# A change to a kernel

A Trainium2 kernel in raw Bass. Each change is traced through the code before it is run; then its result is given, and at the end why.

## The inputs

From the reference program:

~~~python
kernel_name = 'mk_perceiver_d2_seqx_r4_9baca3'
~~~

The reference program's inputs, by name, type and shape:

~~~text
x: float32 [1, 128, 256]
ctx_1024: float32 [1, 12544, 256]
mask_BxSxS2_bf1: bool [1, 128, 12544]
L0_xattn_Wq: float32 [256, 256]
L0_xattn_Wkv: float32 [256, 512]
L0_xattn_Wo: float32 [256, 256]
L0_attn_Wq: float32 [256, 768]
L0_attn_Wk: float32 [256, 768]
L0_attn_Wv: float32 [256, 1536]
L0_attn_Wg: float32 [256, 1536]
L0_attn_Wo: float32 [1536, 256]
L0_attn_conv_q: float32 [768, 4]
L0_attn_conv_k: float32 [768, 4]
L0_attn_conv_v: float32 [1536, 4]
L0_attn_Wgk: float32 [256, 12]
L0_attn_Wb: float32 [256, 12]
L0_attn_b_b: float32 [12]
L0_attn_A_log: float32 [12]
L0_attn_dt_bias: float32 [12]
L0_attn_g_norm_weight: float32 [128]
L0_ffn_router_w: float32 [8, 256]
L0_ffn_router_b: float32 [8]
L0_ffn_expert_w: float32 [8, 256, 256]
L0_ffn_expert_b: float32 [8, 256]
L1_xattn_Wq: float32 [256, 256]
L1_xattn_bq: float32 [256]
L1_xattn_Wk: float32 [256, 256]
L1_xattn_bk: float32 [256]
L1_xattn_Wv: float32 [256, 256]
L1_xattn_bv: float32 [256]
L1_attn_Wqkv: float32 [768, 256]
L1_attn_Wout: float32 [256, 256]
L1_attn_Wgate: float32 [256, 256]
L1_attn_bgate: float32 [256]
L1_attn_decay_param: float32 [16]
L1_ffn_Wg: float32 [256, 8]
L1_ffn_bg: float32 [8]
L1_ffn_We: float32 [8, 256, 256]
L1_ffn_be: float32 [8, 256]
~~~

## The kernel

This version passes the check below. Parts that the changes do not touch are left out, as marked.

~~~python
from contextlib import ExitStack
import concourse.bass as bass
from concourse import mybir
F32 = mybir.dt.float32
BF16 = mybir.dt.bfloat16
U8 = mybir.dt.uint8
ALU = mybir.AluOpType
ACT = mybir.ActivationFunctionType
AX = mybir.AxisListType
P = 128
D = 256
DC = D // P
M = 12544
CT = 7
CH = CT * P
HT = (4, 3)
HW = (HT[0] * P, HT[1] * P)
HO = (0, HW[0])
HCH = CH // 2
NCH = M // CH
# ... lines 21 to 23 left out
TWO_ONES = 1.0 + 127.0 / 65536.0
H0, D0 = 4, 64
S0 = D0 ** -0.5
H1, D1 = 16, 16
S1 = D1 ** -0.5
# ... lines 29 to 31 left out
NJ = len(K_TERM)
KROWS = NJ * D1
KONES = KROWS + 3
VW = H1 * (D1 + 1) + D1 - 1
NH, DK, DV = 12, 64, 128
KB = NH * DK // P
VB = NH * DV // P
CB = 2 * KB + VB
TAPS = 4
GH = 4
NG = NH // GH
# ... lines 43 to 46 left out
def build(nc, a, out):
# ... lines 48 to 50 left out
    def S(name):
        if name not in sems:
            sems[name] = nc.alloc_semaphore(name)
        return sems[name]
# ... lines 55 to 73 left out
    def sb(st, name, shape, dt=F32):
        return st.enter_context(nc.sbuf_tensor(name, shape, dt))
# ... lines 76 to 81 left out
    with ctx:
        psum = ctx.enter_context(nc.psum_tensor("bank", [P, 8, 512], F32))
        bank = [psum[:, i, :] for i in range(8)]
        bankb = [b.bitcast(BF16) for b in bank]
        keep = ctx.enter_context(ExitStack())
        xres = sb(keep, "xres", [P, D])
        ident = sb(keep, "ident", [P, P])
        identb = sb(keep, "identb", [P, P], BF16)
        onesb = sb(keep, "onesb", [P, P], BF16)
        tri = sb(keep, "tri", [P, P])
        below = sb(keep, "below", [P, P])
        mhalf = sb(keep, "mhalf", [P, NH])
        level = sb(keep, "level", [P, len(LEVELS) - 1, P])
        half = sb(keep, "half", [P, 2])
        stats = sb(keep, "stats", [P, 6])
        mv = sb(keep, "mv", [P, 2])
        rstd = sb(keep, "rstd", [P, 1])
        xn = sb(keep, "xn", [P, D])
        hT = sb(keep, "hT", [P, DC, P])
# ... lines 101 to 109 left out
            pool.wait_ge(S(tag + "_var"), 1)
            pool.tensor_scalar(rstd[:], mv[:, 1:2], LN_EPS, None, ALU.add).then_inc(S(tag + "_rstd"), 1)
            pool.wait_ge(S(tag + "_rstd"), nth(tag + "_rstd"))
            pool.tensor_tensor(rstd[:], rstd[:], mhalf[:, 0:1], ALU.pow).then_inc(S(tag + "_rstd"), 1)
            pool.wait_ge(S(tag + "_rstd"), nth(tag + "_rstd"))
        def ln_pe(pe, tag, b):
            pe.wait_ge(S(tag + "_xn"), 1)
            for k in range(DC):
                ins = pe.transpose(bank[b][:, k * P:(k + 1) * P], xn[:, k * P:(k + 1) * P], ident[:])
            ins.then_inc(S(tag + "_xnT"), 1)
        def spin(pe, b, n):
            for _ in range(n):
                pe.matmul(bank[b][:, 0:P], ident[:], ident[:], start=True, stop=True)
        def ln_act(act, tag, b):
            act.wait_ge(S(tag + "_xnT"), 1)
            act.copy(hT[:].rearrange("p k t -> p (k t)"), bank[b][:, 0:D]).then_inc(S(tag + "_hT"), 1)
        WTq = sb(keep, "WTq", [P, DC, D])
        b1 = sb(keep, "b1", [P, 2, DC])
        ew = sb(keep, "ew", [P, E * DC, D])
        rwmoe0 = sb(keep, "rwmoe0", [E, D])
        SQ = 32
        QC = D * SQ // P
        HG = HCH // SQ
        Wv01 = sb(keep, "Wv01", [P, DC, 2, D])
        ctxT0 = sb(keep, "ctxT0", [P, DC, CH])
        ctxA = sb(keep, "ctxA", [P, CH // SQ, QC])
        ctxL = ctxA[:].rearrange("p g c -> p (g c)").rearrange("p (i m) -> p i m", i=DC)
# ... lines 137 to 152 stand in the diff
            if part == 0:
                get(Wc[:, :, 0:KB * P], wcols(a["L0_attn_Wq"]))
                get(Wc[:, :, KB * P:2 * KB * P], wcols(a["L0_attn_Wk"]))
            elif part == 1:
                get(Wc[:, :, 2 * KB * P:], wcols(a["L0_attn_Wv"]))
            elif part == 2:
                get(Wg[:], wcols(a["L0_attn_Wg"]))
            elif part == 3:
                get(Wo[:], wcols(a["L0_attn_Wo"], NH))
            elif part == 4:
                get(Wgb[:, :, 0:NH], wcols(a["L0_attn_Wgk"]))
                get(Wgb[:, :, NH:], wcols(a["L0_attn_Wb"]))
            elif part == 5:
                get(convw[:, 0:KB], wcols(a["L0_attn_conv_q"], KB))
                get(convw[:, KB:2 * KB], wcols(a["L0_attn_conv_k"], KB))
                get(convw[:, 2 * KB:], wcols(a["L0_attn_conv_v"], VB))
            elif part == 6:
                get(gbias[:, 0:NH], a["L0_attn_dt_bias"].partition_broadcast(P))
                get(gbias[:, NH:], a["L0_attn_b_b"].partition_broadcast(P))
                get(nA[:], a["L0_attn_A_log"].partition_broadcast(P))
                get(gnw[:], a["L0_attn_g_norm_weight"].partition_broadcast(P))
        GW_LOADS = 14
        WEIGHT_PARTS = 7
        xa = ExitStack()
        Wo0 = sb(xa, "Wo0", [P, DC, D])
        run0 = sb(xa, "run0", [P, 2, H0])
        acc0 = sb(xa, "acc0", [P, H0, D0 + 1])
# ... lines 180 to 203 left out
        v1s = vpair[:, 0:2 * CT * VW].rearrange("p (s t w) -> p s t w", s=2, t=CT)
        ctxM = vpair[:, CT * VW:CT * VW + DC * CH].rearrange("p (i m) -> p i m", i=DC)
        kf = sb(l0, "kf", [P, 2, HW[0]])
        kt3 = [sb(l0, f"kt3{half}", [P, 3, DC, HW[half]], BF16) for half in range(2)]
        raw1 = v0[:, 1].rearrange("p t h d -> p (t h d)")[:, 0:3 * DC * D].rearrange("p (w c d) -> p w c d", w=3, c=DC)
        kscr = [nc.dram_tensor(f"kscr{half}", (NCH, NJ, P, DC, HW[half]), BF16).ap() for half in range(2)]
# ... lines 210 to 213 left out
        NQ = P // SQ
# ... lines 215 to 230 left out
        def load_quarters(eng, tile, m, name):
            rows = m.rearrange("(i t) d -> t i d", t=SQ)
            for j in range(P // SQ):
                eng.dma_start(tile[j * SQ:(j + 1) * SQ], rows[:, :, j * QC:(j + 1) * QC]).then_inc(S(name), 16)
        def load_context(eng, c, s):
            for half in range(2):
                load_quarters(eng, ctx0[s][:, half * HG:(half + 1) * HG], ctx_rows[bass.ds(c * CH + half * HCH, HCH), :],
                              f"ctx0_{s}_{half}")
# ... lines 239 to 246 left out
        def turn_context(dve, k, c, s, n):
            half, i = k // 2, k % 2
            if i == 0:
                dve.wait_ge(S(f"ctx0_{s}_{half}"), 64 * n + 64)
# ... lines 251 to 258 left out
            groups = slice(half * HG, (half + 1) * HG)
# ... lines 260 to 263 left out
        def load_permuted(sp, tile, m, name):
            rows = input_rows(m)
            for j in range(P // SQ):
                sp.dma_start(tile[j * SQ:(j + 1) * SQ], rows[j]).then_inc(S(name), 16)
# ... lines 268 to 284 left out
        def value_ends(pool, s):
            v = v1s[:, s]
            pool.memset(v[:, :, 0:H1 * (D1 + 1)].rearrange("p t (h d) -> p t h d", h=H1)[:, :, :, D1],
                        1.0).then_inc(S("v1_ones"), 1)
            pool.memset(v[:, :, H1 * (D1 + 1):], 0.0).then_inc(S("v1_ones"), 1)
# ... lines 290 to 325 left out
        with nc.Block(no_gpsimd_drain=True) as block:
            @block.gpsimd
            def _(pool):
# ... lines 329 to 363 left out
                def parts(c, k):
                    half, b = k // 2, k % 2
                    kh, f = kt3[half], kf[:, k % 2, 0:HW[half]]
                    pool.wait_ge(S("kvread0"), kv_done(f"J{k}", c))
                    if b == 0:
                        if some(48 * c):
                            pool.wait_ge(S(f"kscr{half}"), 48 * c)
# ... lines 371 to 384 left out
            def _(sp):
# ... lines 386 to 393 left out
                def store_keys(c, half):
                    sp.wait_ge(S("k31"), 4 * c + 2 * half + 2)
                    for j, n in K_RUNS:
                        sp.dma_start(kscr[half][c, j:j + n].rearrange("k p b m -> p k (b m)"),
                                     kt3[half][:, 0:n].rearrange("p k b m -> p k (b m)")).then_inc(S(f"kscr{half}"), 16)
# ... lines 399 to 409 left out
                for b in range(DC):
                    sp.dma_start(b1[:, 1, b:b + 1],
                                 a["L1_xattn_bk"][b * P:(b + 1) * P].rearrange("(h d one) -> d h one", d=D1, one=1),
# ... lines 413 to 427 left out
                for half in range(2):
                    sp.wait_ge(S(f"kscr{half}"), 48 * NCH)
                    sp.wait_ge(S(f"vscr_{half}"), 16 * ((LATE + 1 - half) // 2))
            @block.tensor
            def _(pe):
# ... lines 433 to 437 left out
                def side(op, c, s, n):
# ... lines 439 to 456 left out
                    elif op[0] == "J":
# ... lines 458 to 463 left out
                        for i in range(DC):
                            ins = pe.matmul(bank[kv_bank(op, s)][:, 0:HW[half]], WTk[:, i, b * P:(b + 1) * P],
                                            turned_context(c)[:, i, HO[half]:HO[half] + HW[half]], start=(i == 0), stop=(i == DC - 1))
                        ins.then_inc(S("kv0"), 1)
                    elif op[0] == "S":
# ... lines 469 to 474 left out
                        r = slice(h % 2 * D0, (h % 2 + 1) * D0)
# ... lines 476 to 545 left out
            def _(dve):
                first_vector(dve)
                def side(op, c, s, n):
# ... lines 549 to 566 left out
                    elif op[0] == "W":
                        dve.wait_ge(S("raw1_in"), 144)
                        quarters = raw1.rearrange("p w c (i d) -> p w (c i) d", d=QC)
                        for i in range(DC):
                            for b in range(DC):
                                dve.transpose(WTk[:, i, b * P:(b + 1) * P].rearrange("p (d h) -> p h d", d=D1),
# ... lines 573 to 603 left out
                def turn_exps(c, s, op):
# ... lines 605 to 610 left out
                    rows = sc0[i * SQ:(i + 1) * SQ, s].rearrange("q h (t u m) -> q u h t m", t=CT, u=NQ)
                    dve.transpose(pT0[j * SQ:(j + 1) * SQ, :, :, i * SQ:(i + 1) * SQ].rearrange("m t h q -> m h t q"),
                                  rows[:, j]).then_inc(S("turn0"), 1)
# ... lines 614 to 641 left out
            def _(act):
                first_scalar(act)
                def side(op, c, s, n):
# ... lines 645 to 655 left out
                    elif op[0] == "J":
# ... lines 657 to 662 left out
                        act.activation(kf[:, k % 2, 0:HW[half]], bank[kv_bank(op, s)][:, 0:HW[half]], ACT.Identity,
                                       bias=b1[:, 1, b:b + 1]).then_inc(S("kvread0"), 1)
                    elif op[0] == "V":
# ... lines 666 to 678 left out
                        act.copy(v1s[:, s, k, 0:H1 * (D1 + 1)].rearrange("p (h d) -> p h d", h=H1)[:, :, 0:D1],
                                 bank[kv_bank(op, s)][:, D:2 * D].rearrange("p (h d) -> p h d", h=H1)
# ... lines 681 to 686 left out
                def exps(c, s, half, h):
                    cols = slice(half * HCH, (half + 1) * HCH)
                    act.wait_ge(S("neg0"), c + 1)
                    act.activation(sc0[:, s, h, cols], sc0[:, s, h, cols], ACT.Exp, bias=neg0[:, h:h + 1],
# ... lines 691 to 721 left out
        xpad = sb(gd, "xpad", [P, 2 * KB, P + TAPS - 1])
        cv = sb(gd, "cv", [P, CB, P])
        vp = vpair[:].rearrange("p (k s b t) -> p k s b t", k=TAPS, s=2, b=GH)
# ... lines 725 to 735 left out
        sg = sb(gd, "sg", [P, NH, DV])
# ... lines 737 to 740 left out
        sq = sb(gd, "sq", [P, CB // 2, P])
        AT = sb(gd, "AT", [P, NH, P])
        X = sb(gd, "X", [P, NH, P])
        U = sb(gd, "U", [P, NH, P])
        Z = sb(gd, "Z", [P, NH, P])
        vt = sb(gd, "vt", [P, NH, DV])
        w = sq
        at = sb(gd, "at", [P, NH, P])
        oh = R
        oT = Ek
        GROUPS = ((KB, 4), (KB + 4, 2), (0, 4), (4, 2), (2 * KB, 4), (2 * KB + 4, 4), (2 * KB + 8, 4))
        GBANK = (0, 1, 2, 3, 6, 5, 6)
        PARTS = (0, 0, 2, 3, 5, 7, 9)
        DB, ZB, XB, SIDE = (4, 5, 6), (7, 0, 1), (4, 2, 3), (5, 6, 5)
        KP = (0, 0, 3)
        EBANK = (5, 6, 5, 6, 4, 2, 3, 4)
        EFREED = {2: 1, 3: 2, 7: 5}
        NL = len(LEVELS) - 2
        HALF = P // 2
        def hb(g):
            return slice(g * GH, (g + 1) * GH)
        def b4(i):
            return bank[i][:].rearrange("p (h t) -> p h t", h=GH)
        def two(i, g):
            return psum[:, i:i + 2, g % 2 * D:(g % 2 + 1) * D].rearrange("p e (j t) -> p e j t", t=P)
        MIDBANK = ((5, 0), (4, 0), (4, D), (5, 0), (7, 0), (7, D), (6, 0))
# ... lines 767 to 773 stand in the diff
                sp.dma_start(ew[:], a["L0_ffn_expert_w"].rearrange("e (c p) d -> p (e c) d", p=P)).then_inc(S("ew0_in"), 16)
                sp.dma_start(rwmoe0[:], a["L0_ffn_router_w"]).then_inc(S("moe0rw_in"), 16)
                sp.wait_ge(S("v1mid"), CT)
# ... lines 777 to 782 stand in the diff
                dve.wait_ge(S("o0step"), nth("o0step"))
                dve.tensor_tensor(rd0[:], acc0[:, :, D0], fl0[:], ALU.mult).then_inc(S("o0step"), 1)
                dve.wait_ge(S("o0step"), nth("o0step"))
                dve.reciprocal(rd0[:], rd0[:]).then_inc(S("o0step"), 1)
                dve.wait_ge(S("o0step"), nth("o0step"))
                dve.tensor_tensor(rd0[:], rd0[:], fl0[:], ALU.mult).then_inc(S("o0step"), 1)
                dve.wait_ge(S("o0step"), nth("o0step"))
                o3 = o0[:].rearrange("p (h d) -> p h d", h=H0)
                dve.tensor_tensor(o3, acc0[:, :, 0:D0], bc(rd0[:], 2, [P, H0, D0]), ALU.mult).then_inc(S("o0"), 1)
                dve.wait_ge(S("o0"), nth("o0"))
                dve.wait_ge(S("x1_psum"), 1)
                dve.tensor_tensor(xres[:], xres[:], bank[6][:, 0:D], ALU.add).then_inc(S("x1"), 1)
                dve.wait_ge(S("x1"), nth("x1"))
                ln_dve(dve, "ln1")
                dve.wait_ge(S("gates_psum"), 1)
                dve.tensor_tensor(gz[:], bank[7][:, 0:2 * NH], gbias[:], ALU.add).then_inc(S("gstep"), 1)
                dve.wait_ge(S("gstep"), nth("gstep"))
                dve.tensor_scalar(gp[:], gz[:, 0:NH], -1.0, None, ALU.mult).then_inc(S("gstep"), 1)
                dve.wait_ge(S("gstep"), nth("gstep"))
                dve.tensor_tensor(ge[:, 0:NH], gz[:, 0:NH], gp[:], ALU.min).then_inc(S("gstep"), 1)
                dve.wait_ge(S("gstep"), nth("gstep"))
                dve.tensor_scalar(ge[:, NH:], gz[:, NH:], -1.0, None, ALU.mult).then_inc(S("ge_in"), 1)
                dve.wait_ge(S("ge_in"), nth("ge_in"))
                dve.tensor_scalar(gp[:], gz[:, 0:NH], 0.0, None, ALU.max).then_inc(S("gstep"), 1)
                dve.wait_ge(S("gstep"), nth("gstep"))
                dve.wait_ge(S("ge"), 1)
                dve.tensor_scalar(ge[:], ge[:], 1.0, None, ALU.add).then_inc(S("ge1"), 1)
# ... lines 810 to 819 left out
                for g in range(2):
                    b0, n = GROUPS[g]
                    dve.wait_ge(S("tap"), g + 1)
                    for j in range(TAPS - 1):
# ... lines 824 to 827 left out
                        if j == TAPS - 2:
# ... lines 829 to 840 left out
                for g in range(NG):
# ... lines 842 to 845 left out
                    dve.tensor_tensor(U[:, hb(g)], AT[:, hb(g)], bc(level[:, 0], 1, [P, GH, P]), ALU.mult).then_inc(S("Ustep"), 1)
                    dve.wait_ge(S("Ustep"), g + 1)
                    dve.tensor_tensor(U[:, hb(g)], U[:, hb(g)], bc(ident[:], 1, [P, GH, P]), ALU.add).then_inc(S("U1"), 1)
                    dve.wait_ge(S("U1"), g + 1)
                    dve.transpose(X[:, hb(g)], U[:, hb(g)]).then_inc(S("X1"), 1)
                def values_rows(g):
                    dve.wait_ge(S("vT"), g + 1)
                    dve.tensor_tensor(vt[:, hb(g)], b4(SIDE[g]), bc(rk[:, hb(g)], 2, [P, GH, P]), ALU.mult).then_inc(S("vt"), 1)
# ... lines 854 to 856 left out
                for n in range(1, NL + 1):
                    for g in range(NG):
                        if n > 1:
                            dve.wait_ge(S("X"), NG * (n - 2) + g + 1)
                            dve.transpose(U[:, hb(g)], X[:, hb(g)]).then_inc(S("U"), 1)
                        dve.wait_ge(S("Zmm"), NG * (n - 1) + g + 1)
                        dve.tensor_tensor(Z[:, hb(g)], b4(ZB[g]), bc(level[:, n], 1, [P, GH, P]), ALU.mult).then_inc(S("Z"), 1)
                    if n == 4:
                        dve.wait_ge(S("n2q"), 1)
                        dve.tensor_scalar(tq[:], bank[SIDE[0]][:, 0:NH], 1e-6, DV * LN_EPS * DK, ALU.add, ALU.mult).then_inc(S("tq"), 1)
                    if n == NL:
                        query_rows(2)
                    for g in range(NG):
                        dve.wait_ge(S("XZ"), NG * (n - 1) + g + 1)
# ... lines 871 to 874 left out
                        else:
                            dve.wait_ge(S("U"), NG * (NL - 2) + g + 1)
# ... lines 877 to 882 left out
                for g in range(NG):
                    values_rows(g)
                for g in range(NG):
# ... lines 886 to 890 left out
                def normalised(g):
                    dve.wait_ge(S("og"), g + 1)
                    dve.wait_ge(S("rms"), g + 1)
                    dve.tensor_tensor(oh[:, hb(g)], oh[:, hb(g)], bc(ss[:, hb(g)], 2, [P, GH, DV]), ALU.mult).then_inc(S("on"), 1)
                for g in range(NG):
# ... lines 896 to 899 left out
                    dve.tensor_tensor(oh[:, hb(g)], b4(XB[g]), sg[:, hb(g)], ALU.mult).then_inc(S("og"), 1)
                    if g:
                        normalised(g - 1)
                normalised(NG - 1)
                dve.wait_ge(S("x2_psum"), 1)
                dve.tensor_tensor(xres[:], xres[:], bank[SIDE[0]][:, 0:D], ALU.add).then_inc(S("x2"), 1)
                dve.wait_ge(S("x2"), nth("x2"))
            @block.scalar
            def _(act):
                def tap(g):
                    b0, n = GROUPS[g]
                    act.wait_ge(S("cproj"), g + 1)
                    act.copy(xpad[:, b0:b0 + n, TAPS - 1:], b4(GBANK[g])[:, 0:n])
                    for j in range(n):
                        ins = act.activation(cv[:, b0 + j], bank[GBANK[g]][:, j * P:(j + 1) * P], ACT.Copy,
                                             scale=convw[:, b0 + j, TAPS - 1:TAPS])
                    ins.then_inc(S("tap"), 1)
                def keep_rows(g):
                    b0, n = GROUPS[g]
                    act.wait_ge(S("cproj"), g + 1)
                    act.copy(xpad[:, b0:b0 + n, TAPS - 1:], b4(GBANK[g])[:, 0:n]).then_inc(S("qcopy"), 1)
                def products(g, part):
                    b0, n = GROUPS[g]
                    if part == 0:
                        act.wait_ge(S("cproj"), g + 1)
                        if g >= 4:
                            act.wait_ge(S("convp"), g - 3)
                    for j in range(2 * part, 2 * part + 2):
                        for k in range(TAPS):
                            late, w_ = TAPS - 1 - k, convw[:, b0 + j, k:k + 1]
# ... lines 930 to 935 left out
                def gate(g):
                    act.wait_ge(S("gproj"), g + 1)
                    act.activation(sg[:, hb(g)], b4(SIDE[g]), ACT.Silu).then_inc(S("sg"), 1)
# ... lines 939 to 942 left out
                def take_mid(t, n):
                    b, o = MIDBANK[t]
                    act.wait_ge(S("v1mid_psum"), t + n)
                    act.copy(v1s[:, 0, t:t + n, 0:H1 * (D1 + 1)].rearrange("p t (h d) -> p t h d", h=H1)[:, :, :, 0:D1],
                             bank[b][:, o:o + n * D].rearrange("p (t h d) -> p t h d", t=n, h=H1)).then_inc(S("v1mid"), n)
# ... lines 948 to 969 left out
                for g in range(NG):
# ... lines 971 to 973 left out
                for g in range(NG):
                    act.wait_ge(S("Ek"), g + 1)
                    for h in range(g * GH, (g + 1) * GH):
# ... lines 977 to 980 left out
                act.wait_ge(S("vp_zero"), TAPS - 1)
# ... lines 982 to 986 left out
                for n in range(1, NL):
# ... lines 988 to 991 left out
                    if n == 2:
                        silu(2, "convp", 1)
                        silu(3, "convp", 2)
# ... lines 995 to 998 left out
                    if n == 3:
                        silu(4, "convp", 3)
                        silu(5, "convp", 4)
                    if n == 4:
                        silu(6, "convp", 5)
                for g in range(NG):
                    act.wait_ge(S("wmm"), g + 1)
                    act.copy(w[:, hb(g)], b4(XB[g])).then_inc(S("w"), 1)
                for g in range(NG):
                    act.wait_ge(S("zmm"), g + 1)
                    act.copy(Z[HALF:, hb(g)], b4(ZB[g])[HALF:]).then_inc(S("z"), 1)
                for g in range(NG):
                    act.wait_ge(S("omm"), g + 1)
                    act.activation(Z[:, hb(g)], b4(XB[g]), ACT.Square).then_inc(S("osq"), 1)
                def expert(i):
                    act.wait_ge(S("e0T_psum"), i + 1)
                    act.copy(eT0[:, :, i, :], bank[EBANK[i]][:].rearrange("p (k o) -> p k o", k=DC)).then_inc(S("e0T"), 1)
                for i in range(4):
                    expert(i)
                for g in range(NG):
                    act.wait_ge(S("oT_psum"), g + 1)
                    act.copy(oT[:, hb(g)], b4(ZB[g])).then_inc(S("oT"), 1)
# ... lines 1021 to 1024 left out
            def _(pe):
                def heads(g, b, lhs, rhs, name, transpose=False):
                    for j in range(GH):
                        h = g * GH + j
# ... lines 1029 to 1040 left out
                def gate(g):
                    for k in range(DC):
                        ins = pe.matmul(bank[SIDE[g]][:], hT[:, k, :], Wg[:, k, g * 512:(g + 1) * 512],
# ... lines 1044 to 1049 left out
                def against_keys(g, b, other, name):
                    for h in range(g * GH, (g + 1) * GH):
                        e, o = h % 2, g % 2 * D + h % GH // 2 * P
# ... lines 1053 to 1055 left out
                def into_rows(g):
                    pe.wait_ge(S("oT"), g + 1)
                    for h in range(g * GH, (g + 1) * GH):
                        ins = pe.matmul(bank[SIDE[0]][:, 0:D], oT[:, h], Wo[:, h], start=(h == 0), stop=(h == NH - 1))
                    if g == NG - 1:
                        ins.then_inc(S("x2_psum"), 1)
# ... lines 1062 to 1096 left out
                for g in range(NG):
# ... lines 1098 to 1106 left out
                for g in range(NG):
# ... lines 1108 to 1113 left out
                for n in range(1, NL + 1):
                    for g in range(NG):
                        if n == 1:
                            if g == 1:
                                pe.wait_ge(S("sg"), 1)
                                gate(2)
                            if g == 2:
                                pe.wait_ge(S("sg"), 2)
                                project(4)
                            pe.wait_ge(S("X1"), g + 1)
                        else:
                            pe.wait_ge(S("X"), NG * (n - 2) + g + 1)
                        heads(g, ZB[g], lambda h: AT[:, h], lambda h: X[:, h], "Zmm")
# ... lines 1127 to 1133 left out
                    for g in range(NG):
                        pe.wait_ge(S("Z"), NG * (n - 1) + g + 1)
                        if n > 1:
                            pe.wait_ge(S("U"), NG * (n - 2) + g + 1)
                        if n < NL:
                            heads(g, XB[g], lambda h: U[:, h], lambda h: Z[:, h], "XZ")
                        else:
                            heads(g, XB[g], lambda h: Z[:, h], lambda h: U[:, h], "XZ")
                    if n == 1:
                        pe.wait_ge(S("sg"), 3)
# ... lines 1144 to 1152 left out
                for g in range(NG):
# ... lines 1154 to 1158 left out
                    heads(g, SIDE[g], lambda h: cv[:, 2 * KB + h], None, "vT", True)
                for g in range(NG):
                    pe.wait_ge(S("U5"), g + 1)
                    pe.wait_ge(S("vt"), g + 1)
                    heads(g, XB[g], lambda h: U[:, h], lambda h: vt[:, h], "wmm")
                for g in range(NG):
                    pe.wait_ge(S("w"), g + 1)
                    for j in range(GH):
                        h = g * GH + j
# ... lines 1168 to 1170 left out
                for g in range(NG):
                    pe.wait_ge(S("z"), g + 1)
                    for j in range(GH):
                        h = g * GH + j
# ... lines 1175 to 1177 left out
                for g in range(NG):
                    pe.wait_ge(S("dl"), g + 1)
                    heads(g, XB[g], lambda h: at[:, h], lambda h: w[:, h], "omm")
                def expert(i):
                    if i in (2, 3):
                        pe.wait_ge(S("e0T"), EFREED[i])
                    if EBANK[i] in XB and i < 7:
                        pe.wait_ge(S("og"), XB.index(EBANK[i]) + 1)
# ... lines 1186 to 1189 left out
                    ins.then_inc(S("e0T_psum"), 1)
                pe.wait_ge(S("ew0_in"), 16)
                for i in range(4):
                    expert(i)
                for g in range(NG):
                    pe.wait_ge(S("on"), g + 1)
                    heads(g, ZB[g], lambda h: oh[:, h], None, "oT_psum", True)
# ... lines 1197 to 1201 left out
                into_rows(NG - 1)
            @block.gpsimd
            def _(pool):
                pool.memset(xpad[:, :, 0:TAPS - 1], 0.0).then_inc(S("xpad_zero"), 1)
                ln_pool(pool, "ln1")
                pool.wait_ge(S("vscr_mid"), 16)
                for j in range(TAPS - 1):
                    pool.memset(vp[:, j, :, :, 0:TAPS - 1 - j].rearrange("p s b t -> p (s b) t"), 0.0).then_inc(S("vp_zero"), 1)
                def add_taps(g):
                    b0, n = GROUPS[g]
                    c, t = cv[:, b0:b0 + n], [vp[:, k, g % 2, 0:n] for k in range(TAPS)]
# ... lines 1213 to 1217 left out
                    pool.tensor_tensor(c, c, t[0], ALU.add).then_inc(S("convp"), 1)
                pool.wait_ge(S("U1"), NG)
# ... lines 1220 to 1224 left out
                pool.wait_ge(S("Ec"), NG)
# ... lines 1226 to 1228 left out
                pool.tensor_scalar(gnw[:], gnw[:], float(DV) ** 0.5, None, ALU.mult).then_inc(S("gnw"), 1)
                pool.wait_ge(S("gnw"), 1)
                pool.wait_ge(S("sg"), NG)
                pool.tensor_tensor(sg[:], sg[:], bc(gnw[:], 1, [P, NH, DV]), ALU.mult).then_inc(S("sgw"), 1)
                for g in range(NG):
                    pool.wait_ge(S("ss"), 2 * g + 2)
                    pool.tensor_tensor(ss[:, hb(g)], ss[:, hb(g)], mhalf[:, hb(g)], ALU.pow).then_inc(S("rms"), 1)
                spent.extend(name for name in sems if name not in STILL)
# ... lines 1237 to 1239 left out
        gw.close()
        def experts(tag, router, router_rows, router_bias, expert_bias, top, last, loads=None, clears=None, turned=None, x=xres, turn_last=None, rw=None):
# ... lines 1242 to 1292 left out
            def mixture_tensor(pe):
# ... lines 1294 to 1316 left out
                if turn_last:
                    pe.wait_ge(S("e0T"), E)
# ... lines 1319 to 1392 left out
                        dve.tensor_tensor(xres[:], xres[:], bank[2][:, 0:D], ALU.add).then_inc(S(n("step")), 1)
                        dve.wait_ge(S(n("step")), nth(n("step")))
                    dve.wait_ge(S(n("y")), e // 2 + 1 + e // (E - 1))
                    dve.scalar_tensor_tensor(out=xres[:], in0=y_psum(e),
                                                 scalar=wr[:, e:e + 1], in1=xres[:], op0=ALU.mult, op1=ALU.add
                                                 ).then_inc(S(n("step" if e < E - 1 else "x")), 1)
                    if e < E - 1:
                        dve.wait_ge(S(n("step")), nth(n("step")))
                dve.wait_ge(S(n("x")), 1)
            return mo, mixture_sync, mixture_gpsimd, mixture_tensor, mixture_scalar, mixture_vector
        lw = ExitStack()
        lraw = sb(lw, "lraw", [P, 10, D])
        QAT = DC * 10 * P
        OAT = QAT + H1 * P
        lT = home[:, 0:QAT].rearrange("p (k b o) -> p k b o", k=DC, b=10)
        qrows = home[0:KONES, QAT:OAT].bitcast(BF16).rearrange("r (s h q) -> r s h q", s=2, h=H1)
        ots1 = home[:, OAT:OAT + GH * P]
        o1 = home[:, OAT + GH * P:OAT + GH * P + D]
        blk16 = home[:, OAT + GH * P + D:OAT + GH * P + D + P]
        qf = home[:, OAT + GH * P + D + P:OAT + GH * P + 2 * D + P].rearrange("p (b q) -> p b q", b=DC)
        q3 = home[:, OAT + GH * P + 2 * D + P:OAT + GH * P + 2 * D + P + 3 * DC * P // 2].bitcast(BF16).rearrange(
            "p (t b q) -> p t b q", t=3, b=DC)
        dec = sb(lw, "dec", [P, DC])
        bg = sb(lw, "bg", [P, DC])
        xb = ExitStack()
        acc1 = sb(xb, "acc1", [P, H1, D1 + 1])
# ... lines 1419 to 1426 stand in the diff
        dm1 = sb(l1, "dm1", [P, 2, H1])
        f1 = sb(l1, "f1", [P, 2, H1])
        HP = 32
        neg1 = sb(l1, "neg1", [P, H1])
        n31 = sb(l1, "n31", [P, 3, HP], BF16)
        n3T1 = sb(l1, "n3T1", [3 * HP, 2, P], BF16)
        p1 = sb(l1, "p1", [P, PR, GH * P])
# ... lines 1434 to 1446 stand in the diff
                             vscr[c, :, tiles].rearrange("p t w -> p (t w)")).then_inc(S(f"v1_{c % R1}"), 16)
        def l1_loads(sp):
            o = (0, 6, 8, 10)
            for k, name in enumerate(("L1_attn_Wqkv", "L1_attn_Wout", "L1_attn_Wgate")):
                sp.dma_start(lraw[:, o[k]:o[k + 1]], wcols(a[name], o[k + 1] - o[k])).then_inc(S("lraw_in"), 16)
            dp = a["L1_attn_decay_param"].rearrange("(c h) -> c h", c=DC)
            for c in range(DC):
                sp.dma_start(dec[:, c:c + 1], dp[c].unsqueeze(1).to_broadcast([HL // DC, DL]).unsqueeze(2)
                             ).then_inc(S("dec_in"), 16)
# ... lines 1456 to 1463 stand in the diff
            pool.memset(acc1[:], 0.0).then_inc(S("acc1"), 1)
            pool.memset(run1[:], LOWEST).then_inc(S("run1_lowest"), 1)
            value_ones(pool, 1)
        def value_ones(pool, r):
            pool.memset(v1[:, r, :, 0:H1 * (D1 + 1)].rearrange("p t (h d) -> p t h d", h=H1)[:, :, :, D1],
                        1.0).then_inc(S("v1late_ones"), 1)
            pool.memset(v1[:, r, :, H1 * (D1 + 1):], 0.0).then_inc(S("v1late_ones"), 1)
        release(spent)
        v1late = v1[:, 1:3].rearrange("p r t w -> p (r t) w")
        LATES = (LATE, NCH - 1)
        LU = 2 * CT
        LBANK = (4, 5, 7)
        LAFTER = (4, 5, 7, 8, 10, 11, 13, 14, 16, 17, 18, 20)
        LATE_FIRST = 2 + sum(1 for n in LAFTER if n <= H1 + 2)
        NPICK = 4
        PBANK = (4, 5, 6, 7)
        def turn_last_tensor(pe):
            for i in (6, 7):
                for k in range(DC):
                    for c in range(DC):
                        ins = pe.transpose(bank[EBANK[i]][:, (k * DC + c) * P:(k * DC + c + 1) * P],
                                           ew[:, i * DC + c, k * P:(k + 1) * P], ident[:])
                ins.then_inc(S("e0T_psum"), 1)
        def turn_last_scalar(act):
            for i in (6, 7):
                act.wait_ge(S("e0T_psum"), i + 1)
                act.copy(eT0[:, :, i, :], bank[EBANK[i]][:].rearrange("p (k o) -> p k o", k=DC)).then_inc(S("e0T"), 1)
# ... lines 1491 to 1493 left out
        SM1, ST1, OT1 = (0, 2), (4, 5, 6), 7
        LB = (6, 7, 0, 1, 2)
        UNITS = CT * H1 // GH
# ... lines 1497 to 1527 left out
        PRO1 = tuple(("S", 0, h) for h in range(H1)) + (("S", 1, 0), ("S", 1, 1), ("S", 1, 2), ("M", 0, 0)) + tuple(("S", 1, h) for h in range(3, SPLIT))
# ... lines 1529 to 1532 left out
        def krow(h):
            return h % (P // D1) * DC + h // (P // D1)
        def second_sync(sp):
            def rows(c):
                sp.wait_ge(S("n3T1"), c + 1)
                for k in range(3):
                    sp.dma_start(qrows[KROWS + k:KROWS + k + 1, c % 2],
                                 n3T1[k * HP:k * HP + H1, c % 2, :]).then_inc(S(f"mrow1_{c % 2}"), 16)
            def late_weights(sp, part):
                if part == 0:
                    sp.dma_start(ew[:], a["L1_ffn_We"].rearrange("e (c p) d -> p (e c) d", p=P)).then_inc(S("moe1ew_in"), 16)
            gather(sp, 1, 0)
            gather(sp, 1, 1)
            sp.wait_ge(S("qpicked"), NPICK)
            sp.dma_start(qrows[0:KROWS, 1], qrows[0:KROWS, 0]).then_inc(S("qrows_copy"), 16)
# ... lines 1548 to 1552 left out
            rows(0)
            gather(sp, 2, 0)
            gather(sp, 2, 1)
# ... lines 1556 to 1559 left out
            for c in range(NCH):
                if R1 <= c + 2 < NCH:
                    sp.wait_ge(S("st1"), UNITS * c)
                    gather(sp, c + 2, 1)
                    sp.wait_ge(S("pv1"), UNITS * c)
                    fetch_values(sp, c + 2)
                if c + 1 < NCH:
                    rows(c + 1)
                if c + 3 < NCH:
                    sp.wait_ge(S("st1"), UNITS * c + HT[0] * 4)
                    gather(sp, c + 3, 0)
                else:
                    late_weights(sp, c + 3 - NCH)
        def make_picks(pool):
# ... lines 1574 to 1576 left out
            for j in range(NJ):
                pool.tensor_copy(picks[:, :, Q_TERM[j], j * D1:(j + 1) * D1],
                                 identb[:].rearrange("p (l d) -> p l d", d=D1)).then_inc(S("picks"), 1)
        def second_gpsimd(pool):
            def maximum(c):
# ... lines 1582 to 1585 left out
                    pool.wait_ge(S("mt1"), c)
                pool.tensor_scalar(n31[:, 0, 0:H1], run1[:, s], -1.0, None, ALU.mult).then_inc(S("maxstep1"), 1)
                pool.wait_ge(S("maxstep1"), 4 * c + 2)
                pool.tensor_tensor(neg1[:], neg1[:], n31[:, 0, 0:H1], ALU.subtract).then_inc(S("maxstep1"), 1)
                pool.wait_ge(S("maxstep1"), 4 * c + 3)
                pool.tensor_copy(n31[:, 1, 0:H1], neg1[:]).then_inc(S("maxstep1"), 1)
                pool.wait_ge(S("maxstep1"), 4 * c + 4)
                pool.tensor_tensor(n31[:, 2, 0:H1], neg1[:], n31[:, 1, 0:H1], ALU.subtract).then_inc(S("n31"), 1)
                if some(c - 1):
                    pool.wait_ge(S("f1"), c - 1)
                pool.tensor_tensor(dm1[:, s], run1[:, 1 - s], run1[:, s], ALU.subtract).then_inc(S("dm1"), 1)
            def rescale(c):
                pool.wait_ge(S("acc1"), 2 * c + 1)
                pool.wait_ge(S("f1"), c + 1)
                pool.tensor_tensor(acc1[:], acc1[:], bc(f1[:, c % 2, :], 2, [P, H1, D1 + 1]), ALU.mult).then_inc(S("acc1"), 1)
            def block_mask():
                pool.memset(blk16[:], 1.0).then_inc(S("blk16"), 1)
                pool.wait_ge(S("blk16"), nth("blk16"))
                v = blk16[:].rearrange("p (b u) -> p b u", u=DL)
                pool.affine_select(out=v, in_=v, compare_op=ALU.is_ge, fill=0.0, base=0,
                                              pattern=[[-DL, P // DL], [0, DL]], channel_multiplier=1).then_inc(S("blk16"), 1)
                pool.wait_ge(S("blk16"), nth("blk16"))
                pool.affine_select(out=v, in_=v, compare_op=ALU.is_ge, fill=0.0, base=DL - 1,
                                              pattern=[[DL, P // DL], [0, DL]], channel_multiplier=-1).then_inc(S("blk16"), 1)
            make_picks(pool)
            ln_pool(pool, "ln2")
            pool.wait_ge(S("qpick_psum"), NPICK)
# ... lines 1613 to 1632 stand in the diff
            def sm_free(op):
                i = SMPOS[op] - 2
                if i >= 0:
                    kind, c, h = SMSEQ[i]
                    if kind == "S":
                        pe.wait_ge(S("smread1"), H1 * c + h + 1)
                    elif kind == "M":
                        pe.wait_ge(S("n3T1"), c + 1)
                    else:
                        pe.wait_ge(S("acc1"), 2 * c + 3)
            def score(c, h):
                r, b = c % R1, sm_bank(("S", c, h))
                if h == 0:
                    for half in range(2):
                        pe.wait_ge(S(f"krows{half}_{r}"), 16 * GPARTS * (c // R1 + 1))
# ... lines 1648 to 1654 stand in the diff
                sm_free(("M", c, 0))
                pe.transpose(bankb[sm_bank(("M", c, 0))][0:3 * HP, 0:P], n31[:].rearrange("p k h -> p (k h)"),
                             identb[:]).then_inc(S("mt1"), 1)
            def turn(c):
                pe.wait_ge(S("ots1"), c + 1)
                sm_free(("R", c, 0))
                b = sm_bank(("R", c, 0))
                for j in range(4):
                    ins = pe.transpose(bank[b][:, j * P:(j + 1) * P], ots1[:, j * P:(j + 1) * P], ident[:])
                ins.then_inc(S("ob1"), 1)
            def side(kind, c, h):
                if kind == "S":
                    score(c, h)
                elif kind == "M":
                    turn_maximum(c)
                else:
                    turn(c)
            def scores(c, u):
                t, j, g = u // 4, u % 4, UNITS * c + u
                if u == 0:
                    if c == 0:
                        pe.wait_ge(S("krows_ones"), 2)
                    if c == 1:
                        pe.wait_ge(S("krows_ones"), 4)
                        pe.wait_ge(S("qrows_copy"), 16)
                    pe.wait_ge(S(f"mrow1_{c % 2}"), 48 * (c // 2 + 1))
                if some(g - 2):
                    pe.wait_ge(S("exp1"), g - 2)
                half = t // HT[0]
# ... lines 1684 to 1690 stand in the diff
                t, j, g = u // 4, u % 4, UNITS * c + u
                pe.wait_ge(S("exp1"), g + 1)
                if u == 0:
                    if some(c):
                        pe.wait_ge(S("ots1"), c)
                    pe.wait_ge(S(f"v1_{c % R1}"), 32 * (c // R1 + 1))
                for i in range(GH):
                    h = GH * j + i
                    ins = pe.matmul(bank[OT1][32 * i:32 * i + 32, j * P:(j + 1) * P],
                                    v1[:, c % R1, t, h * (D1 + 1):h * (D1 + 1) + 32],
                                    p1[:, g % PR, i * P:(i + 1) * P],
                                    start=(u == 0), stop=(t == CT - 1), skip_group_check=True)
                ins.then_inc(S("pv1"), 1)
            spin(pe, 3, 10)
            ln_pe(pe, "ln2", 4)
            spin(pe, 3, 2)
            pe.wait_ge(S("ln2_hT"), 1)
            for b in range(DC):
                for i in range(DC):
                    ins = pe.matmul(bank[5][:, b * P:(b + 1) * P], WTq[:, i, b * P:(b + 1) * P],
                                    hT[:, i, :], start=(i == 0), stop=(i == DC - 1))
            ins.then_inc(S("q1_psum"), 1)
            pe.wait_ge(S("lraw_in"), 48)
            for i, b in enumerate(LB):
                for k in range(DC):
                    for c in range(2):
                        ins = pe.transpose(bank[b][:, (k * 2 + c) * P:(k * 2 + c + 1) * P],
# ... lines 1718 to 1730 left out
            def pick_rows(i):
                pe.wait_ge(S("lT"), (0, 0, 1, 2)[i])
                for l in range(2):
                    for k in range(3):
                        ins = pe.matmul(bank[PBANK[i]][0:KROWS, l * D:(l + 1) * D], picks[:, 2 * i + l, k, :],
# ... lines 1736 to 1773 left out
        def second_vector(dve):
# ... lines 1775 to 1788 left out
            def largest(c, h):
                b = sm_bank(("S", c, h))
                dve.wait_ge(S("sm1"), H1 * c + h + 1)
# ... lines 1792 to 1799 left out
            def running(c):
                s = c % 2
                dve.wait_ge(S("smread1"), H1 * (c + 1))
# ... lines 1803 to 1805 left out
            def add_values(c):
                dve.wait_ge(S("acc1"), 2 * c + 2)
                dve.wait_ge(S("ob1"), c + 1)
                dve.tensor_tensor(acc1[:], acc1[:],
                                  bank[sm_bank(("R", c, 0))].rearrange("p (h d) -> p h d", h=H1)[:, :, 0:D1 + 1],
                                  ALU.add).then_inc(S("acc1"), 1)
            def side(kind, c, h):
                if kind == "S":
                    largest(c, h)
                    if h == H1 - 1:
# ... lines 1816 to 1834 left out
        def second_scalar(act):
# ... lines 1836 to 1840 left out
            def softmax(c, u):
                g = UNITS * c + u
                act.wait_ge(S("st1"), g + 1)
                if some(g - PR + 1):
                    act.wait_ge(S("pv1"), g - PR + 1)
                act.activation(p1[:, g % PR, :], bank[ST1[g % 3]][:], ACT.Exp).then_inc(S("exp1"), 1)
# ... lines 1847 to 1851 left out
            for i in range(NPICK):
                act.wait_ge(S("qpick_psum"), i + 1)
                act.copy(qrows[0:KROWS, 0].rearrange("r (b l) q -> r l b q", b=DC)[:, 2 * i:2 * i + 2],
                         bank[PBANK[i]][0:KROWS].rearrange("r (l b q) -> r l b q", l=2, b=DC)).then_inc(S("qpicked"), 1)
            def take_late(i):
# ... lines 1857 to 1859 left out
                act.copy(v1late[:, i, 0:H1 * (D1 + 1)].rearrange("p (h d) -> p h d", h=H1)[:, :, 0:D1],
                         bank[LBANK[i % 3]][:, 0:D].rearrange("p (h d) -> p h d", h=H1)).then_inc(S("v1late"), 1)
# ... lines 1862 to 1883 left out
        l1.close()
# ... lines 1885 to 1901 left out
        def linear_vector(dve):
            dve.wait_ge(S("acc1"), 2 * NCH + 1)
            dve.reciprocal(rd1[:], acc1[:, :, D1]).then_inc(S("lstep"), 1)
            dve.wait_ge(S("lstep"), nth("lstep"))
            o3 = o1[:].rearrange("p (h d) -> p h d", h=H1)
            dve.tensor_tensor(o3, acc1[:, :, 0:D1], bc(rd1[:], 2, [P, H1, D1]), ALU.mult).then_inc(S("lstep"), 1)
# ... lines 1908 to 1979 left out
        def linear_tensor(pe):
# ... lines 1981 to 1994 left out
            for i, part in ((3, 1), (4, 0), (5, 2)):
                for c in range(DC):
                    for k in range(DC):
                        ins = pe.matmul(bank[i][:, c * P:(c + 1) * P], lT[:, k, DC * part + c, :], hT[:, k, :],
# ... lines 1999 to 2035 left out
        with nc.Block(no_gpsimd_drain=True) as block:
            @block.sync
            def _(sp):
# ... lines 2039 to 2043 left out
            def _(pool):
# ... lines 2045 to 2049 left out
            def _(pe):
# ... lines 2051 to 2055 left out
            def _(act):
# ... lines 2057 to 2061 left out
            def _(dve):
# ... lines 2063 to 2087 left out
~~~

## The check

Each version is built for the chip and then run in the instruction-level simulator with its race detector on. The run must end, and the outputs must be finite and agree with the reference within bounds. A version can fail by a data race, a semaphore race, a deadlock, NaN or inf, wrong values, a read of memory that it has not written, or a refusal by the build. The simulator fills memory that was never written with NaN and refuses most reads of bytes that still belong to an earlier tile.

## Change 1, to the kernel above

~~~diff
--- before.py
+++ after.py
@@ -137,16 +137,16 @@
         LATE = NCH - 3
         home = sb(keep, "home", [P, DC * CB * P])
         eT0 = home[:, 0:DC * E * D].rearrange("p (k e d) -> p k e d", k=DC, e=E)
+        Wg = sb(keep, "Wg", [P, DC, NH * DV])
+        vpair = sb(keep, "vpair", [P, TAPS * 2 * GH * P])
         gw = ExitStack()
         Wc = home[:].rearrange("p (k o) -> p k o", k=DC)
-        Wg = sb(gw, "Wg", [P, DC, NH * DV])
         Wo = sb(gw, "Wo", [P, NH, D])
         Wgb = sb(gw, "Wgb", [P, DC, 2 * NH])
         convw = sb(gw, "convw", [P, CB, TAPS])
         gbias = sb(gw, "gbias", [P, 2 * NH])
         nA = sb(gw, "nA", [P, NH])
         gnw = sb(gw, "gnw", [P, DV])
-        vpair = sb(gw, "vpair", [P, TAPS * 2 * GH * P])
         def load_later_weights(eng, part):
             def get(dst, src):
                 eng.dma_start(dst, src).then_inc(S("gw_in"), 16)
@@ -767,7 +767,16 @@
         def even_odd(tile, g):
             return tile[:, hb(g)].rearrange("p (j e) t -> p e j t", e=2)
         spent = []
-        STILL = ("rms", "og", "on", "oT_psum", "oT", "ew0_in", "e0T_psum", "e0T", "x2_psum", "x2", "vscr_mid", "moe0rw_in")
+        STILL = ("rms", "og", "on", "oT_psum", "oT", "ew0_in", "e0T_psum", "e0T", "x2_psum", "x2", "vscr_mid", "moe0rw_in", "krows0_0", "krows1_0")
+        R1, GPARTS = 3, 4
+        krows = [[vpair[0:KONES].bitcast(BF16).rearrange("r (h m) -> r h m", h=H1)],
+                 [Wg[0:KONES].rearrange("r c n -> r (c n)").bitcast(BF16).rearrange("r (h m) -> r h m", h=H1)]]
+        def gather(sp, c, half):
+            for part in range(GPARTS):
+                heads = slice(part * H1 // GPARTS, (part + 1) * H1 // GPARTS)
+                sp.dma_start(krows[half][c % R1][0:KROWS, heads].rearrange("r h m -> r (h m)"),
+                             kscr[half][c].rearrange("j (d h) b m -> (j d) (h b) m", d=D1)[:, heads].rearrange("r h m -> r (h m)")
+                             ).then_inc(S(f"krows{half}_{c % R1}"), 16)
         with nc.Block(no_gpsimd_drain=True) as block:
             @block.sync
             def _(sp):
@@ -777,6 +786,10 @@
                 sp.dma_start(vscr[NCH - 2].rearrange("p t w -> p (t w)"),
                              v1s[:, 0].rearrange("p t w -> p (t w)")).then_inc(S("vscr_mid"), 16)
                 sp.wait_ge(S("vscr_mid"), 16)
+                sp.wait_ge(S("sg"), NG)
+                gather(sp, 0, 1)
+                sp.wait_ge(S("convp"), 5)
+                gather(sp, 0, 0)
             @block.vector
             def _(dve):
                 dve.tensor_scalar(fl0[:], run0[:, 1], -MASKED / 2, None, ALU.is_gt).then_inc(S("o0step"), 1)
@@ -1419,8 +1432,10 @@
         bv1 = sb(xb, "bv1", [P, D])
         rd1 = sb(xb, "rd1", [P, H1])
         l1 = ExitStack()
-        R1, PR = 3, 8
-        krows = [sb(l1, f"krows{half}", [KONES, R1, H1, HW[half]], BF16) for half in range(2)]
+        PR = 8
+        krest = [sb(l1, f"krest{half}", [KONES, R1 - 1, H1, HW[half]], BF16) for half in range(2)]
+        for half in range(2):
+            krows[half].extend(krest[half][:, r] for r in range(R1 - 1))
         v1 = sb(l1, "v1", [P, R1, CT, VW])
         mx1 = sb(l1, "mx1", [P, 2, H1])
         run1 = sb(l1, "run1", [P, 2, H1])
@@ -1434,13 +1449,6 @@
         HB = P // D1
         pickhome = v1[:, 2].rearrange("p t w -> p (t w)")[:, 0:3 * HB * KROWS // 2]
         picks = pickhome.bitcast(BF16).rearrange("p (l k r) -> p l k r", l=HB, k=3)
-        GPARTS = 4
-        def gather(sp, c, half):
-            for part in range(GPARTS):
-                heads = slice(part * H1 // GPARTS, (part + 1) * H1 // GPARTS)
-                sp.dma_start(krows[half][0:KROWS, c % R1, heads].rearrange("r h m -> r (h m)"),
-                             kscr[half][c].rearrange("j (d h) b m -> (j d) (h b) m", d=D1)[:, heads].rearrange("r h m -> r (h m)")
-                             ).then_inc(S(f"krows{half}_{c % R1}"), 16)
         def fetch_values(sp, c):
             for tiles in (slice(0, HT[0]), slice(HT[0], CT)):
                 sp.dma_start(v1[:, c % R1, tiles].rearrange("p t w -> p (t w)"),
@@ -1456,8 +1464,6 @@
             sp.dma_start(bg[:], a["L1_attn_bgate"].rearrange("(c p) -> p c", c=DC),
                          allow_slow_non_contiguous=True).then_inc(S("bg_in"), 16)
             sp.dma_start(bv1[:], a["L1_xattn_bv"].partition_broadcast(P)).then_inc(S("bv1_in"), 16)
-            gather(sp, 0, 0)
-            gather(sp, 0, 1)
             fetch_values(sp, 0)
         def l1_clears(pool):
             pool.memset(n31[:], 0.0).then_inc(S("n31_zero"), 1)
@@ -1613,20 +1619,19 @@
             value_ones(pool, 2)
             pool.wait_ge(S("v1late_ones"), 4)
             pool.wait_ge(S("q3"), 3)
-            def ones_rows(half, slots):
-                pool.memset(krows[half][KROWS:KONES, slots].rearrange("p s h m -> p (s h m)").bitcast(F32),
-                            TWO_ONES).then_inc(S("krows_ones"), 1)
+            def ones_rows(rows):
+                pool.memset(rows.bitcast(F32), TWO_ONES).then_inc(S("krows_ones"), 1)
                 pool.wait_ge(S("krows_ones"), nth("krows_ones"))
-            ones_rows(0, slice(0, 1))
-            ones_rows(1, slice(0, 1))
-            ones_rows(0, slice(1, R1))
+            for half in range(2):
+                ones_rows(krows[half][0][KROWS:KONES].rearrange("p h m -> p (h m)"))
+            ones_rows(krest[0][KROWS:KONES].rearrange("p s h m -> p (s h m)"))
             for c in range(NCH):
                 maximum(c)
                 if c:
                     rescale(c - 1)
                 else:
                     pool.wait_ge(S("dm1"), 1)
-                    ones_rows(1, slice(1, R1))
+                    ones_rows(krest[1][KROWS:KONES].rearrange("p s h m -> p (s h m)"))
                     block_mask()
             rescale(NCH - 1)
         def second_tensor(pe):
@@ -1648,7 +1653,7 @@
                 sm_free(("S", c, h))
                 for half in range(2):
                     ins = pe.matmul(bank[b + half][:, 0:HW[half]], qrows[0:KROWS, 0, h, :],
-                                    krows[half][0:KROWS, r, krow(h), :], start=True, stop=True)
+                                    krows[half][r][0:KROWS, krow(h), :], start=True, stop=True)
                 ins.then_inc(S("sm1"), 1)
             def turn_maximum(c):
                 pe.wait_ge(S("n31"), c + 1)
@@ -1684,7 +1689,7 @@
                 cols = slice((t - half * HT[0]) * P, (t - half * HT[0] + 1) * P)
                 for i in range(GH):
                     h = GH * j + i
-                    ins = pe.matmul(bank[ST1[g % 3]][:, i * P:(i + 1) * P], krows[half][:, c % R1, krow(h), cols],
+                    ins = pe.matmul(bank[ST1[g % 3]][:, i * P:(i + 1) * P], krows[half][c % R1][:, krow(h), cols],
                                     qrows[:, c % 2, h, :], start=True, stop=True)
                 ins.then_inc(S("st1"), 1)
             def values(c, u):
~~~

### Trace

1. The diff in order.
   - Hunk 1: `Wg` [P, 2, 1536] and `vpair` [P, 4096] move from stack `gw` to `keep`.
   - Hunk 2: `STILL` gains `krows0_0` and `krows1_0`. `krows[0][0]` becomes a view of `vpair`, `krows[1][0]` a view of `Wg`. `gather` moves up.
   - Hunk 3: the sync queue of the delta-rule block gains `wait sg>=NG`, `gather(0,1)`, `wait convp>=5`, `gather(0,0)`.
   - Hunk 4: `krest` holds two slots per half and `krows[half]` is extended by them.
   - Hunks 5 and 6: the old `gather` definition and the two early gathers in the load function go.
   - Hunk 7: `ones_rows` takes a row view.
   - Hunks 8 and 9: PE operands are re-indexed as `krows[half][r]`.

2. Do the views fit? `vpair` has 4*2*4*128 = 4096 fp32, 16384 B per partition. Half 0 needs 16 heads * 512 * 2 B = 16384 B. `Wg` has 2*1536*4 = 12288 B and half 1 needs 16*384*2 = 12288 B. Both split exactly with h=16. `KONES` is at most 128, since the old tile already used it as its partition count.

3. Slot indices. c % 3 = 0 gives the view, 1 gives `krest[:, 0]`, 2 gives `krest[:, 1]`. c = 0, 3, ..., 12 use slot 0; c = 13 (`NCH` = 14) uses slot 1. The semaphore `krows{half}_{c%3}` still gains 64 per gather, against `16 * GPARTS * (c // R1 + 1)`: 64 for c = 0, 128 for c = 3, 320 for c = 12. Counts agree, provided slot 0's semaphores are not cleared between blocks, and they are in `STILL`.

4. Ones rows. Pool writes rows KROWS..KONES of the two slot-0 views (increments 1 and 2), then `krest[0]` (3), then `krest[1]` (4) in the c = 0 trip. PE waits `krows_ones` >= 2 at c = 0 and >= 4 at c = 1. Those are the same four increments as before. The score matmul reads only rows 0:KROWS, and the gather writes only those, so the memsets touch different partitions. No unwritten bytes are read.

5. Is `Wg` dead when `gather(0,1)` writes it? Readers are the `gate(g)` matmuls into `SIDE[g]`, which end in `gproj`. The scalar queue's `gate(g)` waits `gproj` >= g+1 and increments `sg`. `sg` = 3 therefore follows the last gate matmul. The weight load ended before the matmuls. The write is ordered after the reads.

6. Is `vpair` dead when `gather(0,0)` writes it? `v1s[:, 0]` is stored to `vscr`, and sync waits `vscr_mid` >= 16 first. The tap products use vp slots g % 2; `products` waits `convp` >= g-3 for g >= 4, so g = 4 waits for 1, which is group 2's sum. Groups 2 to 6 give `convp` 1 to 5. At 5 the last `add_taps` finished its final add. The intermediate waits of `add_taps` are among left out lines, but its final add depends on them. The data side closes.

7. Is `kscr` complete? The first block's sync queue ends with waits `kscr{half}` >= 48 * NCH, before this block. The DRAM reads are ordered.

8. Space. From `gw` to `keep` goes 28672 B, kept alive through the experts phase and `lw`; `krest` gives the same 28672 B back in `l1`. The peak at `l1` is unchanged by that exchange. The phase after `l1` closes now has 28672 B less, and its total cannot be formed from the printed lines.

9. The new waits `sg` and `convp` sit on the sync queue. Who else touches those semaphores? At the end of Pool's function in this block stands `spent.extend(name for name in sems if name not in STILL)`, followed by three left out lines, later `release(spent)`. Does the clearing happen inside this block, on Pool? The content of `STILL` answers: `rms`, `og`, `on`, `oT_psum`, `x2_psum`, `x2` have all their printed waits in this block, and each wait comes after Pool's last instructions. If the clear stood behind the block's end, there would be no need to exempt `rms` or `x2`. `vscr_mid` is exempt although Pool waits for it itself, and the sync queue's own `wait_ge(S("vscr_mid"), 16)` is the wait that Pool's progress does not order. The list is thus exactly the names with a wait not proven past when Pool reaches its end.

10. Do the old spent names fit that reading? `v1mid` is waited by sync at CT, then the `vscr_mid` DMA follows, and Pool waits `vscr_mid` >= 16: ordered. `omm`, waited by the scalar queue, leads to `osq`, then `ss`, and Pool waits `ss` >= 6: ordered. `dl` on PE precedes `omm`: ordered. The reading holds for each name checked.

11. Apply it to the new waits. Sync waits `sg` >= 3 and later `convp` >= 5. Neither name is in `STILL`; both are in `sems` by then, so both go into `spent`. Does Pool wait on anything that sync does after those waits? After `wait vscr_mid`, sync produces only `krows1_0` and `krows0_0` increments, and no printed Pool line in this block waits for them. Pool's last waits are `sgw` inputs (`sg` >= NG), then `ss` 2, 4, 6, all from scalar, PE and vector work. PE's `ew0_in` wait comes from a DMA issued before sync's new waits. No chain leads from sync passing `convp` >= 5 to Pool's clear.

12. Consequence. Pool may set `sg` and `convp` to 0 while sync has not yet passed its wait. In ordinary timing sync passes `convp` >= 5 well before `ss` reaches 6, so values would likely be right; yet a slow sync queue (four gather DMAs are issued between the two waits) could miss the value and hang. The Trainium overview states that engines are independent and synchronise only through semaphores, so nothing else orders them. A detector of unordered clears has a definite case.

13. Remaining places. The load function's removal of two gathers takes no waits with it. Later slot-0 gathers wait `st1` >= UNITS*c as before. `krows0_0` completion in a later block is waited on by PE.

14. Weighing. Data ordering, counts and sizes close. The remaining fault is the clear of `sg` and `convp` not ordered with sync's new waits; the clear itself is in left out lines, but `STILL` implies it. The unformed space sum is second. The forecast is a semaphore race.

Verdict before the run: it fails with a semaphore race (chance of passing: 23 in 100).

### Result

The version failed with a semaphore race.

~~~text
SemaphoreRace: Pool (I-4606) clears semaphore 165:sg from 3 to 0 and is not ordered after SP (I-3637)'s wait for it >= 3, which this update can make false again: on hardware the wait may pass before that, after it, or never.
~~~

## Trying a fix

Steps 9 to 12 found this fault. Pool (I-4606) clears semaphore 165:sg from 3 to 0, while SP (I-3637)'s new wait for >= 3 has no path to that clear. The wait for `convp` >= 5 lacks one too. One Pool wait on the gather issued behind both supplies it, without further live semaphores.

~~~diff
--- before.py
+++ after.py
@@ -1247,4 +1247,5 @@
                     pool.wait_ge(S("ss"), 2 * g + 2)
                     pool.tensor_tensor(ss[:, hb(g)], ss[:, hb(g)], mhalf[:, hb(g)], ALU.pow).then_inc(S("rms"), 1)
+                pool.wait_ge(S("krows0_0"), 16 * GPARTS)
                 spent.extend(name for name in sems if name not in STILL)
                 clear(pool, spent)
~~~

Sync issues `gather(sp, 0, 0)` only after its waits for `sg` and `convp`, so its full count of 64 on `krows0_0` puts both before Pool's clear. Pool gives all five `convp` increments earlier, so no cycle arises. `krows0_0` is in `STILL` and keeps 64 for PE. Space and semaphore numbers are unchanged. The remaining risk is a second fault in a later block, or in left out accesses to `vpair` or `Wg`, hidden by this one. Chance of passing: 84 in 100.

The patched version passed the check.

The run confirms that Pool's wait on `krows0_0` orders both of SP's new waits before the clear; it was not made on a chip. The patch cures the race but adds more order than needed: Pool now waits until gather (0, 0) has landed, though SP's passing its waits would do. Its overlap past Pool's end is given up. Adding `sg` and `convp` to `STILL` is another place to mend.

## Why change 1 failed

A semaphore may be cleared only after every wait for a count that the clear takes away has passed. A wait by the clearing engine itself shows that the count was reached, not that another queue has passed its own wait. The trace drew this from `spent.extend(name for name in sems if name not in STILL)`. Before the change the printed sync lines of this block had no wait on `sg` or `convp`, so their clear had no wait of SP to respect.

On a chip the harm is possible: the Trainium skill's overview says the engines run in parallel and synchronise only through semaphores, so a late SP could find 0 and wait for ever. With SP on time, the run would be right.

The trace in hindsight. The forecast was right. Step 11 decided it, and step 12 drew the consequence.

Step 13 is inexact in "Later slot-0 gathers wait `st1` >= UNITS*c as before": that holds for half 1, while half 0 waits for `UNITS * c + HT[0] * 4`. Both waits are unchanged, so nothing rests on it.

Step 9 inferred the place of the clear from `STILL`, since those lines are left out; the message confirms that Pool clears, and the patch's context line `clear(pool, spent)` shows the place. Its "exactly the names with a wait not proven past" is too strong: `moe0rw_in` is in `STILL` with no printed wait in this block. Its "each wait comes after Pool's last instructions" is too strong as well: the vector queue's wait for `rms` >= 1 may pass before Pool's third increment of `rms`. Step 6 rested partly on unprinted lines of `add_taps`. The patched version settles steps 6 and 8 for the simulator and build: the views of `vpair` and `Wg`, and the space, hold.

To carry over. When a change adds a wait on an existing semaphore from another engine, check every later clear of that semaphore: the clearing engine must be ordered after the new wait, not merely after the increments.
